# Neighbour-maximum phase: half-size adjacency buffer loaded in two halves, double-buffered running maxima, and the group merge deferred into the next group

A Trainium2 kernel in raw Bass, reviewed for correctness before it was run.

## The reference

~~~python
import numpy as np
import jax
import jax.numpy as jnp
def _softmax(x, axis=-1):
    return jax.nn.softmax(x, axis=axis)
def _gelu(x):
    return jax.nn.gelu(x, approximate=True)
def _silu(x):
    return jax.nn.silu(x)
def _sigmoid(x):
    return jax.nn.sigmoid(x)
def _layernorm(x, axis=-1, eps=1e-05):
    m = jnp.mean(x, axis=axis, keepdims=True)
    v = jnp.var(x, axis=axis, keepdims=True)
    return (x - m) / jnp.sqrt(v + eps)
def _scatter_add(tgt, idx, src, axis=0):
    return tgt.at[idx].add(src)
def _segment_sum(src, seg, n):
    return jax.ops.segment_sum(src, seg, n)
kernel_name = 'mk_adj_ffn_d1_adj_r2_e88384'
def setup_inputs(seed: int=0):
    np.random.seed(seed)
    _w = jnp.asarray
    def _rec_inputs():
        import jax
        import jax.numpy as jnp
        _gk = jax.random.key(seed)
        x = -0.0005146 + 1 * jax.random.normal(jax.random.fold_in(_gk, 1), (8, 1024, 128), jnp.float32)
        _a = jax.random.bernoulli(jax.random.fold_in(_gk, 2), 0.015625, (8, 1024, 1024))
        adj = _a.astype(jnp.int32)
        return (x, adj)
    x, adj = _rec_inputs()
    def _L0_gnn_setup():
        import jax, jax.numpy as jnp
        import numpy as np
        B, N, C, OUT, S = (4, 1024, 128, 128, 25)
        DENSITY = 0.008
        key = jax.random.key(seed)
        kA, kX, kW = jax.random.split(key, 3)
        A = jax.random.bernoulli(kA, DENSITY, (B, N, N)).astype(jnp.int32)
        X = jax.random.normal(kX, (B, N, C), dtype=jnp.float32)
        W = jax.random.normal(kW, (2 * C, OUT), dtype=jnp.float32) * np.float32(1.0 / np.sqrt(2 * C))
        b = jnp.zeros((OUT,), dtype=jnp.float32)
        return {'A': A, 'X': X, 'W': W, 'b': b}
    _L0_gnn_all = _L0_gnn_setup()
    _L0_gnn_in = {k: v for k, v in _L0_gnn_all.items() if k in ('W', 'b')}
    del _L0_gnn_all
    def _L0_ffn_setup():
        import jax, jax.numpy as jnp
        import numpy as np
        B, S, H, F, E, K = (8, 2048, 128, 256, 16, 2)
        EPS = 1e-05
        key = jax.random.key(seed)
        ks = jax.random.split(key, 9)
        sc = 0.02
        return {'x': jax.random.normal(ks[0], (B, S, H), dtype=jnp.float32), 'gate_w': jax.random.normal(ks[1], (H, E), dtype=jnp.float32) * sc, 'gate_b': jnp.zeros((E,), dtype=jnp.float32), 'w1': jax.random.normal(ks[2], (E, H, F), dtype=jnp.float32) * sc, 'b1': jnp.zeros((E, F), dtype=jnp.float32), 'w2': jax.random.normal(ks[3], (E, F, H), dtype=jnp.float32) * sc, 'b2': jnp.zeros((E, H), dtype=jnp.float32), 'gamma': jnp.ones((H,), dtype=jnp.float32), 'beta': jnp.zeros((H,), dtype=jnp.float32)}
    _L0_ffn_all = _L0_ffn_setup()
    _L0_ffn_in = {k: v for k, v in _L0_ffn_all.items() if k in ('gate_w', 'gate_b', 'w1', 'b1', 'w2', 'b2', 'gamma', 'beta')}
    del _L0_ffn_all
    return {'x': x, 'adj': adj, 'L0_gnn_W': _L0_gnn_in['W'], 'L0_gnn_b': _L0_gnn_in['b'], 'L0_ffn_gate_w': _L0_ffn_in['gate_w'], 'L0_ffn_gate_b': _L0_ffn_in['gate_b'], 'L0_ffn_w1': _L0_ffn_in['w1'], 'L0_ffn_b1': _L0_ffn_in['b1'], 'L0_ffn_w2': _L0_ffn_in['w2'], 'L0_ffn_b2': _L0_ffn_in['b2'], 'L0_ffn_gamma': _L0_ffn_in['gamma'], 'L0_ffn_beta': _L0_ffn_in['beta']}
def reference(x, adj, L0_gnn_W, L0_gnn_b, L0_ffn_gate_w, L0_ffn_gate_b, L0_ffn_w1, L0_ffn_b1, L0_ffn_w2, L0_ffn_b2, L0_ffn_gamma, L0_ffn_beta):
    import jax
    import jax.numpy as jnp
    def _L0_gnn_ref(A, X, W, b):
        import jax, jax.numpy as jnp
        import numpy as np
        B, N, C, OUT, S = (4, 1024, 128, 128, 25)
        DENSITY = 0.008
        mask = A != 0
        neg_inf = jnp.float32(-jnp.inf)
        pri = -jnp.arange(N, dtype=jnp.float32)
        scores = jnp.where(mask, pri, neg_inf)
        vals, idx = jax.lax.top_k(scores, S)
        valid = vals > neg_inf
        feats = jax.vmap(lambda x, i: x[i])(X, idx)
        feats = jnp.where(valid[..., None], feats, neg_inf)
        agg = feats.max(axis=2)
        degree = mask.sum(axis=-1)
        agg = jnp.where((degree <= S)[..., None], jnp.maximum(agg, 0.0), agg)
        h = jnp.concatenate([X, agg], axis=-1)
        out = jax.nn.relu(jnp.einsum('bnf,fo->bno', h, W) + b)
        return out
    def _L0_ffn_ref(x, gate_w, gate_b, w1, b1, w2, b2, gamma, beta):
        import jax, jax.numpy as jnp
        import numpy as np
        B, S, H, F, E, K = (8, 2048, 128, 256, 16, 2)
        EPS = 1e-05
        gate_logits = x @ gate_w + gate_b
        topk_vals, topk_idx = jax.lax.top_k(gate_logits, K)
        topk_w = jax.nn.softmax(topk_vals, axis=-1)
        h = jax.nn.relu(jnp.einsum('bsh,ehf->bsef', x, w1) + b1)
        expert_out = jnp.einsum('bsef,efh->bseh', h, w2) + b2
        sel = jnp.take_along_axis(expert_out, topk_idx[:, :, :, None], axis=2)
        moe = jnp.sum(topk_w[..., None] * sel, axis=2)
        y = x + moe
        mu = jnp.mean(y, axis=-1, keepdims=True)
        var = jnp.var(y, axis=-1, keepdims=True)
        return (y - mu) / jnp.sqrt(var + EPS) * gamma + beta
    x = x + _L0_gnn_ref(adj, _layernorm(x, axis=-1), L0_gnn_W, L0_gnn_b)
    x = x + _L0_ffn_ref(_layernorm(x, axis=-1), L0_ffn_gate_w, L0_ffn_gate_b, L0_ffn_w1, L0_ffn_b1, L0_ffn_w2, L0_ffn_b2, L0_ffn_gamma, L0_ffn_beta)
    return x
_drawn_inputs = setup_inputs
def setup_inputs(seed=0):
    import zlib
    import numpy as np
    out = dict(_drawn_inputs(seed))
    spreads = {'L0_gnn_b': (0.0, 0.1),
     'L0_ffn_gate_b': (0.0, 0.27),
     'L0_ffn_b1': (0.0, 0.8),
     'L0_ffn_b2': (0.0, 0.286),
     'L0_ffn_gamma': (1.0, 0.2),
     'L0_ffn_beta': (0.0, 0.1)}
    factors = {'L0_ffn_w1': 3.987, 'L0_ffn_w2': 3.149}
    for name, (base, spread) in spreads.items():
        noise = np.random.default_rng([zlib.crc32(name.encode()), seed]).standard_normal(out[name].shape)
        drawn = base * np.exp(spread * noise) if base else spread * noise
        out[name] = jnp.asarray(drawn.astype(out[name].dtype))
    for name, factor in factors.items():
        out[name] = (out[name] * factor).astype(out[name].dtype)
    return out
~~~

## The kernel before

This version passed the check below.

Parts that the change does not touch are left out, as marked.

~~~python
from contextlib import ExitStack
import numpy as np
import concourse.bass as bass
from concourse import mybir
F32 = mybir.dt.float32
F16 = mybir.dt.float16
I32 = mybir.dt.int32
U32 = mybir.dt.uint32
ALU = mybir.AluOpType
ACT = mybir.ActivationFunctionType
AX = mybir.AxisListType
P = 128
B, N, C = 8, 1024, 128
S = 25
E, F = 16, 256
FC = F // P
TILES = B * N // P
GT = 4
GROUPS = TILES // GT
GN = GT * P
BT = N // P
GB = BT // GT
ROWS = N + 1
EPS = 1e-5
LOWEST = -3.0e38
TOP = 8
ROUNDS = -(-(S + 1) // TOP)
RUNS = N // P
R, L = 5, 5
HIT = 64.0
DROP = 64.0
SCALE = 1024.0
PERIODS = R
PU = RUNS // 2 + 1
MIDDLE = PU // 2
UNITS = PERIODS * PU
MASKS = 2 * PERIODS
RING = 3
BANKS = [u % RING for u in range(UNITS - 1)] + [(UNITS - 1) % RING if (UNITS - 1) % RING else 1]
MASK_RING = 5
assert R == L and MASKS % MASK_RING == 0 and RUNS % 2 == 0 and S < HIT
def shape_constants():
    first = np.zeros((P, 2 * P), np.float32)
    first[:, :P] = np.eye(P)
    first[:, P:P + E] = np.arange(E)
    first[:, P + E:P + E + TILES] = (np.arange(TILES) // BT) * ROWS + N
    priority = np.broadcast_to((N - np.arange(N)).astype(np.float16), (P, N))
    count = np.triu(np.ones((P, P)))
# ... lines 49 to 51 left out
HALVES = 2
TR = HALVES * P
QUEUE = B * N + TR
MOE_TILES = 2 * B * N // TR + E
ROW_TILES = E * QUEUE // TR + 1
SLOTS = 4
AHEAD = 3
GB2 = 4
GRID_COLS = GT * E + 2 * TILES + MOE_TILES
CW = C + 1
NOWHERE = 2 * B * N
NOBODY = float(1 << 20)
assert NOWHERE + MOE_TILES * TR < NOBODY
assert QUEUE % TR == 0 and MOE_TILES % SLOTS == 0 and TR == 1 << (TR.bit_length() - 1)
def moe_constants():
    start = np.arange(E) * QUEUE
    grid = np.zeros((P, GRID_COLS), np.float32)
    grid[:, 0:GT * E] = np.tile(start, GT)
    token = (np.arange(TILES) * P).reshape(GROUPS, 1, GT) + np.arange(2).reshape(1, 2, 1) * B * N
    grid[:, GT * E:GT * E + 2 * TILES] = token.reshape(-1) + np.arange(P)[:, None]
    grid[:, GT * E + 2 * TILES:] = np.arange(MOE_TILES)
    before = np.stack([np.triu(np.ones((P, P)), 1), np.ones((P, P))], 1)
    nowhere = NOWHERE + np.arange(MOE_TILES * TR).reshape(MOE_TILES, P, HALVES).transpose(1, 0, 2)
# ... lines 75 to 79 left out
        order += [("all", b), ("run", b - 1)]
    order += [("run", RUNS - 1), ("degree", 0)]
    order += [("rest", b) for b in range(RUNS)] + [("rest_count", 0)]
    bank = {"all": lambda b: 0, "run": lambda b: 1, "degree": lambda b: 0,
            "rest": lambda b: (b + 1) % 2, "rest_count": lambda b: 1}
    return [(kind, b, bank[kind](b)) for kind, b in order]
ITEMS = ranking_items()
AT = {(kind, b): n for n, (kind, b, _) in enumerate(ITEMS)}
BEHIND = {}
EDGES_AT = (RUNS + 6, RUNS + 9)
for _kind, _b, _ in ITEMS:
    BEHIND[_kind, _b] = {"all": _b, "run": _b + 1, "degree": RUNS + 1, "rest": RUNS + 4 + _b,
                         "rest_count": 2 * RUNS + 4}[_kind]
assert max(BEHIND.values()) <= UNITS - PU
def build(nc, x, adj, adj_t, W, b, gate_w, gate_b, w1, b1, w2, b2, gamma, beta, small, priority, counting,
          moe_small, gate_consts, nowhere_rows, out):
    with ExitStack() as ctx:
        def sb(name, shape, dt=F32):
            return ctx.enter_context(nc.sbuf_tensor(name, shape, dt))
        const = sb("const", [P, 2 * P])
        eps = sb("eps", [P, 1])
        x_sb = sb("x_sb", [P, TILES, C])
        mean_sb = sb("mean_sb", [P, TILES, 2])
        rstd = sb("rstd", [P, TILES])
        flag = sb("flag", [P, 1], I32)
        weight_all = sb("weight_all", [P, 2, TILES])
        tile_row = sb("tile_row", [1, MOE_TILES], I32)
        tile_expert = sb("tile_expert", [1, MOE_TILES], I32)
        rows_in = nc.dram_tensor("rows_in", (ROW_TILES * TR, CW), F32).ap()
        chosen_rows = nc.dram_tensor("chosen_rows", (NOWHERE + MOE_TILES * TR, C), F32).ap()
        agg_T = sb("agg_T", [P, TILES * P])
        neighbour_maxima(nc, x, adj_t, small, counting, const, eps, x_sb, mean_sb, rstd, agg_T, flag)
        general_maxima(nc, adj, priority, const, x_sb, mean_sb, rstd, agg_T, flag)
        m_all = sb("m_all", [P, TILES, C])
        w1_sb = sb("w1_sb", [P, E, F])
        w2_sb = sb("w2_sb", [P, E, FC * C])
# ... lines 116 to 122 left out
        )
        tokens(nc, W, b, gate_w, gate_b, moe_small, gate_consts, x_sb, mean_sb, rstd, agg_T, m_all,
               weight_all, tile_row, tile_expert, rows_in, const, eps, expert_loads)
        experts(nc, nowhere_rows, w1_sb, b1_sb, w2_sb, b2_sb, const, tile_row, tile_expert, rows_in, chosen_rows)
        results(nc, gamma, beta, out, x_sb, m_all, weight_all, chosen_rows, eps)
    return nc
def neighbour_maxima(nc, x, adj_t, small, counting, const, eps, x_sb, mean_sb, rstd, agg_T, flag):
    with ExitStack() as ctx:
        def sb(name, shape, dt=F32):
            return ctx.enter_context(nc.sbuf_tensor(name, shape, dt))
        def ps(name, shape):
            return ctx.enter_context(nc.psum_tensor(name, shape, F32))
        def sem(name):
            return ctx.enter_context(nc.semaphore(name))
        cnt = sb("cnt", [P, 4, P], F16)
        COUNT, CODE, ALL, LESS = (cnt[:, k, :] for k in range(4))
# ... lines 139 to 142 left out
        nmv = sb("nmv", [P, BT, 2])
        std = sb("std", [P, TILES])
        n_scale = sb("n_scale", [P, TILES])
        n_shift = sb("n_shift", [P, TILES])
        n_next = sb("n_next", [P, BT, C])
        hi_next = sb("hi_next", [P, BT, C], F16)
        lo_next = sb("lo_next", [P, BT, C], F16)
        hi = sb("hi", [P, BT, C], F16)
        lo = sb("lo", [P, BT, C], F16)
        adj_sb = sb("adj_sb", [P, RUNS, GN], I32)
        edge = sb("edge", [P, RUNS, GN], F16)
        run_sum = sb("run_sum", [P, RUNS - 1, GN], F16)
        over = sb("over", [P, 2, GN], F16)
        code = sb("code", [P, 2, RUNS, GN], F16)
        rest = sb("rest", [P, RUNS, GN], F16)
        rest_code = sb("rest_code", [P, 2, RUNS, GN], F16)
        many = sb("many", [P, 2, GN], F16)
        mask = sb("mask", [P, MASK_RING, RUNS, GN], F16)
        best = sb("best", [P, 2, 2, GN])
        junk = sb("junk", [P, GN], F16)
        zero_flag = sb("zero_flag", [P, GROUPS])
        rest_flag = sb("rest_flag", [P, GROUPS])
        flags = sb("flags", [P, 2])
        rank_ps = [ps(f"rank_ps{k}", [P, GN]) for k in range(2)]
        unit_ps = [ps(f"unit_ps{k}", [P, 2, GN]) for k in range(RING)]
        small_in = sem("small_in")
        cnt_in = sem("cnt_in")
        x_in = [sem(f"x_in{k}") for k in range(2)]
        adj_in = sem("adj_in")
        pool_ready = sem("pool_ready")
        stat_steps = sem("stat_steps")
        var_ready = sem("var_ready")
        std_ready = sem("std_ready")
        scale_ready = sem("scale_ready")
        next_ready = sem("next_ready")
        next_steps = sem("next_steps")
        lo_ready = sem("lo_ready")
        parts_ready = sem("parts_ready")
        edge_ready = sem("edge_ready")
        edge_summed = sem("edge_summed")
        rest_ready = sem("rest_ready")
        rest_summed = sem("rest_summed")
        item_done = sem("item_done")
        item_read = sem("item_read")
        mask_ready = sem("mask_ready")
        unit_done = sem("unit_done")
        first_max = sem("first_max")
        unit_used = sem("unit_used")
        best_free = sem("best_free")
        best_merged = sem("best_merged")
        agg_ready = sem("agg_ready")
        flag_steps = sem("flag_steps")
        flags_summed = sem("flags_summed")
        NI = len(ITEMS)
        x_t = x.rearrange("b (t p) c -> p (b t) c", p=P)
        adj_g = adj_t.rearrange("q (k p) i -> q p k i", p=P)
        block = ctx.enter_context(nc.Block())
        @block.sync
        def _(sp):
            sp.dma_start(adj_sb[:], adj_g[0]).then_inc(adj_in, 16)
            sp.dma_start(cnt[:], counting).then_inc(cnt_in, 16)
            sp.dma_start(const[:], small).then_inc(small_in, 16)
            for k in range(4):
                tiles = slice(k * TILES // 4, (k + 1) * TILES // 4)
                sp.dma_start(x_sb[:, tiles, :], x_t[:, tiles, :]).then_inc(x_in[k // 2], 16)
            with sp.Fori(0, GROUPS - 1) as q:
                sp.wait_ge(edge_ready, q + 1)
                sp.dma_start(adj_sb[:], adj_g[q + 1]).then_inc(adj_in, 16)
        @block.gpsimd
        def _(pool):
            g = nc.gpsimd
            g.memset(eps[:], EPS).then_inc(pool_ready, 1)
            g.memset(beyond_s[:], -float(S)).then_inc(pool_ready, 1)
            g.memset(beyond_l[:], -float(L)).then_inc(pool_ready, 1)
            g.memset(ones_f[:], 1.0).then_inc(pool_ready, 1)
            def sums(q, src, ready, summed):
                dst = run_sum
                pool.wait_ge(ready, q + 1)
                for b in range(2, RUNS + 1):
                    if b > 2:
                        pool.wait_ge(summed, q * (RUNS - 1) + (b - 2))
                    before = src[:, 0, :] if b == 2 else dst[:, b - 3, :]
                    g.tensor_tensor(dst[:, b - 2, :], before, src[:, b - 1, :], ALU.add).then_inc(summed, 1)
            def low_part(gr):
                pool.wait_ge(next_ready, gr + 1)
                g.tensor_tensor(lo_next[:], n_next[:], hi_next[:], ALU.subtract).then_inc(lo_ready, 1)
            def prepare(q):
                if not (isinstance(q, int) and q == 0):
                    pool.wait_ge(item_done, q * NI)
                sums(q, edge, edge_ready, edge_summed)
                pool.wait_ge(item_done, q * NI + (AT["degree", 0] + 1))
                sums(q, rest, rest_ready, rest_summed)
            prepare(0)
            low_part(0)
            with pool.Fori(0, B - 1) as gr:
                prepare(gr * GB + 1)
                low_part(gr + 1)
                prepare(gr * GB + 2)
            prepare((B - 1) * GB + 1)
        def rank_item(pe, q, n):
# ... lines 243 to 247 left out
            if earlier:
                pe.wait_ge(item_read, q * NI + (earlier[-1] + 1))
            elif not (isinstance(q, int) and q == 0):
                last = max(k for k in range(NI) if ITEMS[k][2] == bank)
                pe.wait_ge(item_read, q * NI + (last + 1 - NI))
            if kind == "all":
                if b == 0:
                    pe.wait_ge(edge_ready, q + 1)
                if b >= 2:
                    pe.wait_ge(edge_summed, q * (RUNS - 1) + (b - 1))
                ins = t.matmul(dst, COUNT, edge[:, b, :], start=True, stop=(b == 0))
                if b > 0:
                    ins = t.matmul(dst, ALL, edge[:, 0, :] if b == 1 else run_sum[:, b - 2, :],
                                   start=False, stop=True)
            elif kind == "run":
                t.matmul(dst, CODE, edge[:, b, :], start=True, stop=False)
                pe.wait_ge(item_read, q * NI + (AT["all", b] + 1))
                ins = t.matmul(dst, LESS, over[:, b % 2, :], start=False, stop=True)
            elif kind == "degree":
                pe.wait_ge(edge_summed, q * (RUNS - 1) + (RUNS - 1))
# ... lines 268 to 287 left out
        def last_unit(k):
            return max(u for u in range(UNITS) if any(c == k for c, _ in slots_of(u)))
        @block.tensor
        def _(pe):
            t = nc.tensor
            pe.sem_inc(unit_done, UNITS)
            pe.wait_ge(cnt_in, 16)
            pe.wait_ge(pool_ready, 4)
            for n in range(NI):
                rank_item(pe, 0, n)
            def unit(q, gr, h, u):
                if u == 0 and h == 0:
                    pe.wait_ge(parts_ready, 2 * gr + 1)
                if u == MIDDLE and h == 0:
                    pe.wait_ge(parts_ready, 2 * gr + 2)
                same = [k for k in range(UNITS) if BANKS[k] == BANKS[u]]
                before = max(k + UNITS if k < u else k for k in same if k != u)
                pe.wait_ge(unit_used, q * UNITS + (before + 1))
                for s, (k, runs) in enumerate(slots_of(u)):
                    pe.wait_ge(mask_ready, q * MASKS + (k + 1))
                    for b in runs:
                        m = mask[:, k % MASK_RING, b, :]
                        dst = unit_ps[BANKS[u]][:, s, :]
                        t.matmul(dst, hi[:, b, :], m, start=(b == runs[0]), stop=False)
                        ins = t.matmul(dst, lo[:, b, :], m, start=False, stop=(b == runs[-1]))
                ins.then_inc(unit_done, 1)
            def group(q, gr, h, more):
                for u in range(UNITS):
                    unit(q, gr, h, u)
                    if more:
                        for n, (kind, b, _) in enumerate(ITEMS):
                            if BEHIND[kind, b] == u:
                                rank_item(pe, q + 1, n)
            with pe.Fori(0, B - 1) as gr:
                for h in range(GB):
                    group(gr * GB + h, gr, h, True)
            for h in range(GB):
                group((B - 1) * GB + h, B - 1, h, h == 0)
            pe.wait_ge(flag_steps, 2)
            t.matmul(rank_ps[0][:, 0:1], ones_f[:], flags[:, 0:1], start=True, stop=True).then_inc(flags_summed, 1)
        @block.scalar
        def _(act):
            s = nc.scalar
            act.wait_ge(pool_ready, 4)
            def item(q, h, n):
                kind, b, bank = ITEMS[n]
                src = rank_ps[bank][:]
                act.wait_ge(item_done, q * NI + (n + 1))
                if kind == "all":
                    ins = s.activation(over[:, b % 2, :], src, ACT.Relu, bias=beyond_s[:])
                elif kind == "run":
                    ins = s.copy(code[:, h, b, :], src)
                elif kind == "degree":
                    ins = s.activation(many[:, h, :], src, ACT.Relu, bias=beyond_s[:])
                elif kind == "rest":
                    ins = s.copy(rest_code[:, h, b, :], src)
                else:
                    column = slice(0, 1) if isinstance(q, int) and q == 0 else bass.ds(q, 1)
                    ins = s.activation(src, src, ACT.Relu, bias=beyond_l[:],
                                       accum_out=rest_flag[:, column])
                ins.then_inc(item_read, 1)
            def parts(gr):
                if not isinstance(gr, int):
                    act.wait_ge(parts_ready, 2 * gr)
                for t in range(BT):
                    col = bass.ds(gr * BT + t, 1)
                    ins = s.activation(n_next[:, t, :], x_sb[:, col, :], ACT.Identity,
                                       bias=n_shift[:, col], scale=n_scale[:, col])
                ins.then_inc(next_steps, 1)
                act.wait_ge(next_steps, gr + 1)
                s.copy(hi_next[:], n_next[:]).then_inc(next_ready, 1)
            def group(q, gr, h, more):
                ahead = [n for n, (kind, b, _) in enumerate(ITEMS) if BEHIND[kind, b] <= 1]
                if more:
                    for n in ahead:
                        item(q + 1, (h + 1) % 2, n)
                act.wait_ge(best_free, q + 1)
                act.wait_ge(unit_done, q * UNITS + (UNITS + 1))
                s.copy(best[:, 0, :, :], unit_ps[0][:]).then_inc(first_max, 1)
                if more:
                    for n in range(len(ahead), NI):
                        item(q + 1, (h + 1) % 2, n)
            for n in range(NI):
                item(0, 0, n)
            act.wait_ge(var_ready, 1)
            s.activation(std[:], mean_sb[:, :, 1], ACT.Sqrt, bias=eps[:]).then_inc(std_ready, 1)
            act.wait_ge(scale_ready, 1)
            parts(0)
            with act.Fori(0, B - 1) as gr:
                group(gr * GB, gr, 0, True)
                parts(gr + 1)
                group(gr * GB + 1, gr, 1, True)
            group((B - 1) * GB, B - 1, 0, True)
            group((B - 1) * GB + 1, B - 1, 1, False)
        @block.vector
        def _(dve):
            v = nc.vector
            def edges(q, half):
                if half == 0:
                    dve.wait_ge(adj_in, q * 16 + 16)
                runs = slice(half * RUNS // 2, (half + 1) * RUNS // 2)
                ins = v.tensor_scalar(edge[:, runs, :], adj_sb[:, runs, :], 0.0, None, ALU.not_equal)
                if half == 1:
                    ins.then_inc(edge_ready, 1)
            def rests(q, h):
                dve.wait_ge(item_read, q * NI + (AT["run", RUNS - 1] + 1))
                v.tensor_scalar(rest[:], code[:, h, :, :], HIT + R + 0.5, None,
                                ALU.is_gt).then_inc(rest_ready, 1)
            def statistics(first, last):
                with dve.Fori(first, last) as g:
                    dve.sem_clear(stat_steps)
                    for t in range(BT):
                        ins = v.bn_stats(nst[:, t, :], x_sb[:, bass.ds(g * BT + t, 1), :])
                    ins.then_inc(stat_steps, 1)
                    dve.wait_ge(stat_steps, 1)
# ... lines 403 to 409 left out
            edges(0, 1)
            dve.wait_ge(x_in[0], 2 * 16)
            statistics(0, B // 2)
            rests(0, 0)
            dve.wait_ge(x_in[1], 2 * 16)
            statistics(B // 2, B)
            v.engine_nop().then_inc(var_ready, 1)
            dve.wait_ge(std_ready, 1)
            v.reciprocal(rstd[:], std[:]).then_inc(stat_steps, 1)
            dve.wait_ge(stat_steps, 4)
            v.tensor_scalar(n_scale[:], rstd[:], SCALE, None, ALU.mult).then_inc(stat_steps, 1)
            dve.wait_ge(stat_steps, 5)
            v.scalar_tensor_tensor(n_shift[:], mean_sb[:, :, 0], -1.0, n_scale[:], ALU.mult,
                                   ALU.mult).then_inc(scale_ready, 1)
            dve.sem_inc(unit_used, UNITS)
            dve.sem_inc(best_free, 1)
            def take_parts(runs):
                v.tensor_copy(hi[:, runs, :], hi_next[:, runs, :])
                v.tensor_copy(lo[:, runs, :], lo_next[:, runs, :]).then_inc(parts_ready, 1)
            def build_mask(q, h, k):
                old = k - MASK_RING
                if old >= 0:
                    dve.wait_ge(unit_done, q * UNITS + (UNITS + last_unit(old) + 1))
                else:
                    dve.wait_ge(unit_done, q * UNITS + (last_unit(old + MASKS) + 1))
                src, rank = (rest_code if k % 2 else code), k // 2 + 1
                if k == 0:
                    dve.wait_ge(item_read, q * NI + (AT["run", RUNS - 1] + 1))
                if k == 1:
                    dve.wait_ge(item_read, q * NI + NI)
                v.tensor_scalar(mask[:, k % MASK_RING, :, :], src[:, h, :, :], HIT + rank, None,
                                ALU.is_equal).then_inc(mask_ready, 1)
            def use(q, u):
                if u == 0:
                    dve.wait_ge(first_max, q + 1)
                    dve.sem_inc(unit_used, 1)
                    return
                dve.wait_ge(unit_done, q * UNITS + (UNITS + u + 1))
                if u == 1:
                    v.tensor_copy(best[:, 1, :, :], unit_ps[BANKS[u]][:]).then_inc(unit_used, 1)
                    return
                dve.wait_ge(unit_used, q * UNITS + (UNITS + u - 1))
                n = len(slots_of(u))
                mine = best[:, u % 2, 0:n, :]
                v.tensor_tensor(mine, unit_ps[BANKS[u]][:, 0:n, :], mine, ALU.max).then_inc(unit_used, 1)
            def group(q, gr, h, more, edges_too, next_graph):
                for u in range(UNITS):
                    period, k = divmod(u, PU)
                    if more and u == RUNS + 2:
                        rests(q + 1, (h + 1) % 2)
                    if k == MIDDLE and period < PERIODS - 1:
                        build_mask(q, h, 2 * period + 2)
                        build_mask(q, h, 2 * period + 3)
                    if k == MIDDLE and period == PERIODS - 1 and more:
                        build_mask(q + 1, (h + 1) % 2, 0)
                        build_mask(q + 1, (h + 1) % 2, 1)
                    if edges_too and u in EDGES_AT:
                        dve.wait_ge(item_done, q * NI + (NI + AT["degree", 0] + 1))
                        edges(q + 2, EDGES_AT.index(u))
                    if next_graph and u == UNITS - 1:
                        dve.wait_ge(lo_ready, gr + 2)
                        dve.wait_ge(unit_done, q * UNITS + (UNITS + (UNITS - PU + MIDDLE) + 1))
                        take_parts(slice(0, RUNS // 2))
                    use(q, u)
                if next_graph:
                    take_parts(slice(RUNS // 2, RUNS))
                dve.wait_ge(unit_used, q * UNITS + 2 * UNITS)
                columns = bass.ds(q * GN, GN)
                v.tensor_tensor(best[:, 0, :, :], best[:, 0, :, :], best[:, 1, :, :],
                                ALU.max).then_inc(best_merged, 1)
                dve.wait_ge(best_merged, q + 1)
                v.tensor_tensor(agg_T[:, columns], best[:, 0, 0, :], best[:, 0, 1, :],
                                ALU.max).then_inc(agg_ready, 1)
                dve.wait_ge(agg_ready, q + 1)
                dve.sem_inc(best_free, 1)
                v.scalar_tensor_tensor(junk[:], agg_T[:, columns], 0.0, many[:, h, :], ALU.is_equal,
                                       ALU.mult, accum_out=zero_flag[:, bass.ds(q, 1)])
            dve.wait_ge(lo_ready, 1)
            take_parts(slice(0, RUNS // 2))
            take_parts(slice(RUNS // 2, RUNS))
            build_mask(0, 0, 0)
            build_mask(0, 0, 1)
            dve.wait_ge(item_done, NI)
            edges(1, 0)
            edges(1, 1)
            with dve.Fori(0, B - 1) as gr:
                group(gr * GB, gr, 0, True, True, False)
                group(gr * GB + 1, gr, 1, True, True, True)
            group((B - 1) * GB, B - 1, 0, True, False, False)
            group((B - 1) * GB + 1, B - 1, 1, False, False, False)
            dve.drain()
            dve.wait_ge(item_read, GROUPS * NI)
            v.tensor_tensor(zero_flag[:], zero_flag[:], rest_flag[:], ALU.add).then_inc(flag_steps, 1)
            dve.wait_ge(flag_steps, 1)
            v.reduce_max(flags[:, 0:1], zero_flag[:], AX.X).then_inc(flag_steps, 1)
            dve.wait_ge(flags_summed, 1)
            v.tensor_scalar(flag[:], rank_ps[0][:, 0:1], 0.5, None, ALU.is_gt)
def general_maxima(nc, adj, priority, const, x_sb, mean_sb, rstd, agg_T, flag):
    with ExitStack() as ctx:
        def sb(name, shape, dt=F32):
            return ctx.enter_context(nc.sbuf_tensor(name, shape, dt))
        def sem(name):
            return ctx.enter_context(nc.semaphore(name))
        ident = const[:, 0:P]
        none_row = const[:, P + E:P + E + TILES]
        table = nc.dram_tensor("gather_table", (B, ROWS, C), F32).ap()
        table_b = table[:, 0:N, :].rearrange("b (t p) c -> b t p c", p=P)
# ... lines 517 to 520 left out
        n_tile = sb("n_tile", [P, C])
        adj_tile = sb("adj_tile", [P, N], I32)
        score = sb("score", [P, N], F16)
        top = sb("top", [P, ROUNDS * TOP])
        nbr = sb("nbr", [P, S], I32)
        floor = sb("floor", [P, 1])
        got = sb("got", [P, S, C])
        most = sb("most", [P, C])
        tile_agg = sb("tile_agg", [P, C])
        turned = ctx.enter_context(nc.psum_tensor("gen_turned", [P, P], F32))
# ... lines 531 to 545 left out
        def _(sp):
            wanted = sp.value_load(flag[0:1, 0:1], min_val=0, max_val=1)
            with sp.If(wanted > 0):
                sp.dma_start(pri[:], priority).then_inc(pri_in, 16)
                sp.wait_ge(zero_made, 1)
                sp.dma_start(table[:, N, :], zrow[:]).then_inc(table_out, 16)
                with sp.Fori(0, B) as g:
                    for t in range(BT):
                        sp.wait_ge(n_made, g * BT + (t + 1))
                        sp.dma_start(table_b[g, t], n_tile[:]).then_inc(n_stored, 16)
                sp.wait_ge(n_stored, 16 * (TILES + 1))
                sp.wait_ge(table_out, 16)
                sp.sem_inc(table_out, 1)
# ... lines 559 to 584 left out
        def _(dve):
            v = nc.vector
            wanted = dve.value_load(flag[0:1, 0:1], min_val=0, max_val=1)
            with dve.If(wanted > 0):
                dve.sem_inc(n_stored, 16)
                with dve.Fori(0, TILES) as t:
                    tile = bass.ds(t, 1)
                    dve.wait_ge(n_stored, t * 16 + 16)
                    v.tensor_scalar(n_tile[:], x_sb[:, tile, :].rearrange("p a c -> p (a c)"),
                                    mean_sb[:, tile, 0], rstd[:, tile], ALU.subtract,
                                    ALU.mult).then_inc(n_made, 1)
                dve.wait_ge(pri_in, 16)
                with dve.Fori(0, TILES) as t:
# ... lines 598 to 610 left out
                    v.tensor_scalar(nbr[:], top[:, 0:S], -1.0, none_row[:, bass.ds(t, 1)],
                                    ALU.mult, ALU.add).then_inc(nbr_ready, 1)
                    after(v.tensor_scalar(floor[:], top[:, S:S + 1], 0.5, LOWEST, ALU.is_gt, ALU.mult))
                    dve.wait_ge(gathered, t * (16 * S) + 16 * S)
                    after(v.tensor_reduce(most[:], got[:].rearrange("p k c -> p c k"), AX.X, ALU.max))
                    after(v.tensor_scalar(most[:], most[:], floor[:], None, ALU.max))
                    v.tensor_scalar(tile_agg[:], most[:], SCALE, None, ALU.mult).then_inc(tile_ready, 1)
                    dve.wait_ge(tile_turned, t + 1)
                    v.tensor_copy(agg_T[:, bass.ds(t * P, P)], turned[:]).then_inc(tile_done, 1)
                    dve.wait_ge(tile_done, t + 1)
def tokens(nc, W, b, gate_w, gate_b, moe_small, gate_consts, x_sb, mean_sb, rstd, agg_T, m_all,
           weight_all, tile_row, tile_expert, rows_in, const, eps, expert_loads):
    with ExitStack() as ctx:
        def sb(name, shape, dt=F32):
            return ctx.enter_context(nc.sbuf_tensor(name, shape, dt))
        def ps(name, shape, dt=F32):
            return ctx.enter_context(nc.psum_tensor(name, shape, dt))
        def sem(name):
            return ctx.enter_context(nc.semaphore(name))
# ... lines 630 to 637 left out
        EARLIER, ALL = earlier[:, 0, :], earlier[:, 1, :]
# ... lines 639 to 712 left out
        CONST_LOADS = 6
# ... lines 714 to 740 left out
        LAGS = 6
# ... lines 742 to 756 left out
        def _(pool):
# ... lines 758 to 777 left out
            for h in range(2):
                pool.wait_ge(scattered[h], 16 * 2 * GT * (GROUPS // 2))
        @block.vector
        def _(dve):
# ... lines 782 to 857 left out
            def stage_place(it, k):
# ... lines 859 to 861 left out
                if not (isinstance(i, int) and i < 2):
                    dve.wait_ge(scattered[h], half * (16 * 2 * GT))
                dve.wait_ge(place_ready, i + 1)
                v.tensor_tensor(place[:], place_ps[h][:], queue_start, ALU.add).then_inc(place_steps, 1)
                dve.wait_ge(place_steps, 1)
                v.tensor_tensor(picked[:].rearrange("p c a e -> p c (a e)"),
                                chosen[:, these, :].rearrange("p (c a) e -> p c (a e)", c=2),
                                place[:].rearrange("p a e -> p (a e)").unsqueeze(1).to_broadcast([P, 2, GT * E]),
                                ALU.mult).then_inc(place_steps, 1)
                dve.wait_ge(place_steps, 2)
                v.tensor_reduce(placef[:], picked[:].rearrange("p c a e -> p (c a) e"), AX.X,
# ... lines 873 to 923 left out
        def _(act):
            s = nc.scalar
            def step(it, k):
                if exists(it, k, 1):
# ... lines 928 to 932 left out
                    act.wait_ge(nT_turned, i + 1)
                    s.copy(nT[:, h, :, :], turned[:]).then_inc(nT_ready, 1)
                if exists(it, k, 3):
                    i, h, _ = place_of(it, k, 3)
                    if not (isinstance(i, int) and i < 2):
                        act.wait_ge(logit_ready, i - 1)
                    act.wait_ge(m_turned, i + 1)
                    s.copy(mT[:, h, :, :], m_turned_ps[:]).then_inc(mT_ready, 1)
                if exists(it, k, 2):
                    i, h, _ = place_of(it, k, 2)
                    act.wait_ge(x1_stats, i + 1)
                    s.activation(sd[:, h, :], mv[:, h, :, 1], ACT.Sqrt, bias=eps[:]).then_inc(x1_std, 1)
                if exists(it, k, 3):
                    i, h, _ = place_of(it, k, 3)
                    act.wait_ge(m_ready, i + 1)
                    s.copy(m_all[:, bass.ds(i * GT, GT), :], m[:, h, :, :]).then_inc(m_kept, 1)
                if exists(it, k, 5):
                    i, h, half = place_of(it, k, 5)
                    act.wait_ge(m_kept, i + 1)
                    if not (isinstance(i, int) and i < 2):
                        act.wait_ge(scattered[h], half * (16 * 2 * GT))
                    for c in range(2):
                        s.copy(send[:, h, c, :, 0:C], m_all[:, bass.ds(i * GT, GT), :])
                    s.copy(send[:, h, :, :, C],
                           row_numbers[:, bass.ds(i * (2 * GT), 2 * GT)].rearrange("p (c a) -> p c a", c=2)).then_inc(sent_ready, 1)
            stages(act, step)
            act.wait_ge(gap_ready, GROUPS)
            s.activation(eg[:], gap[:], ACT.Exp).then_inc(exp_ready, 1)
            clear_tails(act, 1)
        @block.tensor
        def _(pe):
# ... lines 964 to 1018 left out
            stages(pe, step)
            pe.wait_ge(run_ready, GROUPS + 1)
            pe.wait_ge(slot_ready, GROUPS)
            t.matmul(place_ps[0][:, 0, :], ALL, run[:, GROUPS, :], start=True, stop=True).then_inc(counted, 1)
def experts(nc, nowhere_rows, w1_sb, b1_sb, w2_sb, b2_sb, const, tile_row, tile_expert, rows_in, chosen_rows):
    with ExitStack() as ctx:
        def sb(name, shape, dt=F32):
            return ctx.enter_context(nc.sbuf_tensor(name, shape, dt))
        def ps(name, shape):
            return ctx.enter_context(nc.psum_tensor(name, shape, F32))
        def sem(name):
            return ctx.enter_context(nc.semaphore(name))
# ... lines 1031 to 1057 left out
        LAST = 3
# ... lines 1059 to 1077 left out
        def _(sp):
            def load(it, k, lag):
                tile = tile_of(it, k, lag)
                if tile is None:
# ... lines 1082 to 1084 left out
                if not (isinstance(tile, int) and tile < SLOTS):
                    sp.wait_ge(target_ready, tile - SLOTS + 1)
                sp.dma_start(x_in[:, slot, :, :], tiles_in[row]).then_inc(loaded[slot], 16)
            sp.dma_start(nowhere[:], nowhere_rows).then_inc(nowhere_in, 16)
            for tile in range(AHEAD):
# ... lines 1090 to 1151 left out
        def _(act):
            s = nc.scalar
            def step(it, k):
                if (tile := tile_of(it, k, 0)) is not None:
                    act.wait_ge(x_turned, tile + 1)
                    s.copy(xT[:, k % 2, :, :], xT_ps[k % 2][:]).then_inc(xT_ready, 1)
                if (tile := tile_of(it, k, 2)) is not None:
                    par = (k - 2) % 2
# ... lines 1160 to 1190 left out
def results(nc, gamma, beta, out, x_sb, m_all, weight_all, chosen_rows, eps):
    with ExitStack() as ctx:
        def sb(name, shape, dt=F32):
            return ctx.enter_context(nc.sbuf_tensor(name, shape, dt))
        def sem(name):
            return ctx.enter_context(nc.semaphore(name))
# ... lines 1197 to 1266 left out
        def _(act):
# ... lines 1268 to 1289 left out
            for h in range(2):
                act.wait_ge(out_stored[h], 16 * (GROUPS // 2 + 1))
        @block.vector
        def _(dve):
# ... lines 1294 to 1316 left out
            def stage_scales(it, k):
# ... lines 1318 to 1323 left out
                v.scalar_tensor_tensor(shift[:, h, :], mv[:, h, :, 0], -1.0, rs[:, h, :], ALU.mult,
                                       ALU.mult).then_inc(scales_ready, 1)
            def stage_gamma(it, k):
                i, h = it * GB2 + (k - 2), k % 2
# ... lines 1328 to 1330 left out
                v.tensor_tensor(zg[:, h, :, :], z[:, h, :, :], gamma_sb[:].unsqueeze(1).to_broadcast([P, GT, C]),
                                ALU.mult).then_inc(zg_ready, 1)
            def step(it, k):
                if exists(it, k, 0):
# ... lines 1335 to 1341 left out
INPUTS = ("x", "adj", "L0_gnn_W", "L0_gnn_b", "L0_ffn_gate_w", "L0_ffn_gate_b", "L0_ffn_w1", "L0_ffn_b1",
          "L0_ffn_w2", "L0_ffn_b2", "L0_ffn_gamma", "L0_ffn_beta")
def kernel(**inputs):
# ... lines 1345 to 1352 left out
    args = [nc.dram_tensor(f"in_{k}", v.shape, mybir.dt.from_np(v.dtype), kind="ExternalInput").ap()
            for k, v in laid.items()]
    out = nc.dram_tensor("out", (B, N, C), F32, kind="ExternalOutput").ap()
# ... lines 1356 to 1359 left out
~~~

## The change

The change removes the stall at the end of each group, where the Vector engine waited for its last maxima before merging them and releasing `best`. `best` gets one slot per group parity, and `merge(q - 1, ...)` now runs at unit 2 of group q, so the next group's first units can already proceed. The SBUF for the second slot comes from halving `adj_sb`, which SP fills in two halves handed over through `half_taken` and `edge_ready`. A new semaphore, `flagged`, protects `many`, which is now read later.

~~~diff
--- before.py
+++ after.py
@@ -85,9 +85,9 @@
     return [(kind, b, bank[kind](b)) for kind, b in order]
 ITEMS = ranking_items()
 AT = {(kind, b): n for n, (kind, b, _) in enumerate(ITEMS)}
 BEHIND = {}
-EDGES_AT = (RUNS + 6, RUNS + 9)
+EDGES_AT = (RUNS + 3, RUNS + 10)
 for _kind, _b, _ in ITEMS:
     BEHIND[_kind, _b] = {"all": _b, "run": _b + 1, "degree": RUNS + 1, "rest": RUNS + 4 + _b,
                          "rest_count": 2 * RUNS + 4}[_kind]
 assert max(BEHIND.values()) <= UNITS - PU
@@ -148,18 +148,18 @@
         hi_next = sb("hi_next", [P, BT, C], F16)
         lo_next = sb("lo_next", [P, BT, C], F16)
         hi = sb("hi", [P, BT, C], F16)
         lo = sb("lo", [P, BT, C], F16)
-        adj_sb = sb("adj_sb", [P, RUNS, GN], I32)
+        adj_sb = sb("adj_sb", [P, RUNS // 2, GN], I32)
         edge = sb("edge", [P, RUNS, GN], F16)
         run_sum = sb("run_sum", [P, RUNS - 1, GN], F16)
         over = sb("over", [P, 2, GN], F16)
         code = sb("code", [P, 2, RUNS, GN], F16)
         rest = sb("rest", [P, RUNS, GN], F16)
         rest_code = sb("rest_code", [P, 2, RUNS, GN], F16)
         many = sb("many", [P, 2, GN], F16)
         mask = sb("mask", [P, MASK_RING, RUNS, GN], F16)
-        best = sb("best", [P, 2, 2, GN])
+        best = sb("best", [P, 2, 2, 2, GN])
         junk = sb("junk", [P, GN], F16)
         zero_flag = sb("zero_flag", [P, GROUPS])
         rest_flag = sb("rest_flag", [P, GROUPS])
         flags = sb("flags", [P, 2])
@@ -168,8 +168,9 @@
         small_in = sem("small_in")
         cnt_in = sem("cnt_in")
         x_in = [sem(f"x_in{k}") for k in range(2)]
         adj_in = sem("adj_in")
+        half_taken = sem("half_taken")
         pool_ready = sem("pool_ready")
         stat_steps = sem("stat_steps")
         var_ready = sem("var_ready")
         std_ready = sem("std_ready")
@@ -190,25 +191,36 @@
         unit_used = sem("unit_used")
         best_free = sem("best_free")
         best_merged = sem("best_merged")
         agg_ready = sem("agg_ready")
+        flagged = sem("flagged")
         flag_steps = sem("flag_steps")
         flags_summed = sem("flags_summed")
         NI = len(ITEMS)
         x_t = x.rearrange("b (t p) c -> p (b t) c", p=P)
         adj_g = adj_t.rearrange("q (k p) i -> q p k i", p=P)
         block = ctx.enter_context(nc.Block())
         @block.sync
         def _(sp):
-            sp.dma_start(adj_sb[:], adj_g[0]).then_inc(adj_in, 16)
+            def load(q, half):
+                runs = slice(half * RUNS // 2, (half + 1) * RUNS // 2)
+                sp.dma_start(adj_sb[:], adj_g[q][:, runs, :]).then_inc(adj_in, 16)
+            def load_x(k):
+                tiles = slice(k * TILES // 4, (k + 1) * TILES // 4)
+                sp.dma_start(x_sb[:, tiles, :], x_t[:, tiles, :]).then_inc(x_in[k // 2], 16)
+            load(0, 0)
             sp.dma_start(cnt[:], counting).then_inc(cnt_in, 16)
             sp.dma_start(const[:], small).then_inc(small_in, 16)
-            for k in range(4):
-                tiles = slice(k * TILES // 4, (k + 1) * TILES // 4)
-                sp.dma_start(x_sb[:, tiles, :], x_t[:, tiles, :]).then_inc(x_in[k // 2], 16)
+            load_x(0)
+            sp.wait_ge(half_taken, 1)
+            load(0, 1)
+            for k in range(1, 4):
+                load_x(k)
             with sp.Fori(0, GROUPS - 1) as q:
                 sp.wait_ge(edge_ready, q + 1)
-                sp.dma_start(adj_sb[:], adj_g[q + 1]).then_inc(adj_in, 16)
+                load(q + 1, 0)
+                sp.wait_ge(half_taken, q + 2)
+                load(q + 1, 1)
         @block.gpsimd
         def _(pool):
             g = nc.gpsimd
             g.memset(eps[:], EPS).then_inc(pool_ready, 1)
@@ -337,8 +349,10 @@
                     ins = s.activation(over[:, b % 2, :], src, ACT.Relu, bias=beyond_s[:])
                 elif kind == "run":
                     ins = s.copy(code[:, h, b, :], src)
                 elif kind == "degree":
+                    if not (isinstance(q, int) and q == 0):
+                        act.wait_ge(flagged, q)
                     ins = s.activation(many[:, h, :], src, ACT.Relu, bias=beyond_s[:])
                 elif kind == "rest":
                     ins = s.copy(rest_code[:, h, b, :], src)
                 else:
@@ -362,9 +376,9 @@
                     for n in ahead:
                         item(q + 1, (h + 1) % 2, n)
                 act.wait_ge(best_free, q + 1)
                 act.wait_ge(unit_done, q * UNITS + (UNITS + 1))
-                s.copy(best[:, 0, :, :], unit_ps[0][:]).then_inc(first_max, 1)
+                s.copy(best[:, h, 0, :, :], unit_ps[0][:]).then_inc(first_max, 1)
                 if more:
                     for n in range(len(ahead), NI):
                         item(q + 1, (h + 1) % 2, n)
             for n in range(NI):
@@ -382,14 +396,12 @@
         @block.vector
         def _(dve):
             v = nc.vector
             def edges(q, half):
-                if half == 0:
-                    dve.wait_ge(adj_in, q * 16 + 16)
+                dve.wait_ge(adj_in, q * 32 + 16 * (half + 1))
                 runs = slice(half * RUNS // 2, (half + 1) * RUNS // 2)
-                ins = v.tensor_scalar(edge[:, runs, :], adj_sb[:, runs, :], 0.0, None, ALU.not_equal)
-                if half == 1:
-                    ins.then_inc(edge_ready, 1)
+                ins = v.tensor_scalar(edge[:, runs, :], adj_sb[:], 0.0, None, ALU.not_equal)
+                ins.then_inc(edge_ready if half else half_taken, 1)
             def rests(q, h):
                 dve.wait_ge(item_read, q * NI + (AT["run", RUNS - 1] + 1))
                 v.tensor_scalar(rest[:], code[:, h, :, :], HIT + R + 0.5, None,
                                 ALU.is_gt).then_inc(rest_ready, 1)
@@ -421,9 +433,10 @@
             dve.wait_ge(stat_steps, 5)
             v.scalar_tensor_tensor(n_shift[:], mean_sb[:, :, 0], -1.0, n_scale[:], ALU.mult,
                                    ALU.mult).then_inc(scale_ready, 1)
             dve.sem_inc(unit_used, UNITS)
-            dve.sem_inc(best_free, 1)
+            dve.sem_inc(best_free, 2)
+            dve.sem_inc(flagged, 1)
             def take_parts(runs):
                 v.tensor_copy(hi[:, runs, :], hi_next[:, runs, :])
                 v.tensor_copy(lo[:, runs, :], lo_next[:, runs, :]).then_inc(parts_ready, 1)
             def build_mask(q, h, k):
@@ -438,24 +451,26 @@
                 if k == 1:
                     dve.wait_ge(item_read, q * NI + NI)
                 v.tensor_scalar(mask[:, k % MASK_RING, :, :], src[:, h, :, :], HIT + rank, None,
                                 ALU.is_equal).then_inc(mask_ready, 1)
-            def use(q, u):
+            def use(q, h, u):
                 if u == 0:
                     dve.wait_ge(first_max, q + 1)
                     dve.sem_inc(unit_used, 1)
                     return
                 dve.wait_ge(unit_done, q * UNITS + (UNITS + u + 1))
                 if u == 1:
-                    v.tensor_copy(best[:, 1, :, :], unit_ps[BANKS[u]][:]).then_inc(unit_used, 1)
+                    v.tensor_copy(best[:, h, 1, :, :], unit_ps[BANKS[u]][:]).then_inc(unit_used, 1)
                     return
                 dve.wait_ge(unit_used, q * UNITS + (UNITS + u - 1))
                 n = len(slots_of(u))
-                mine = best[:, u % 2, 0:n, :]
+                mine = best[:, h, u % 2, 0:n, :]
                 v.tensor_tensor(mine, unit_ps[BANKS[u]][:, 0:n, :], mine, ALU.max).then_inc(unit_used, 1)
             def group(q, gr, h, more, edges_too, next_graph):
                 for u in range(UNITS):
                     period, k = divmod(u, PU)
+                    if u == 2 and not (isinstance(q, int) and q == 0):
+                        merge(q - 1, (h + 1) % 2)
                     if more and u == RUNS + 2:
                         rests(q + 1, (h + 1) % 2)
                     if k == MIDDLE and period < PERIODS - 1:
                         build_mask(q, h, 2 * period + 2)
@@ -469,35 +484,39 @@
                     if next_graph and u == UNITS - 1:
                         dve.wait_ge(lo_ready, gr + 2)
                         dve.wait_ge(unit_done, q * UNITS + (UNITS + (UNITS - PU + MIDDLE) + 1))
                         take_parts(slice(0, RUNS // 2))
-                    use(q, u)
+                    use(q, h, u)
                 if next_graph:
                     take_parts(slice(RUNS // 2, RUNS))
+            def merge(q, h):
                 dve.wait_ge(unit_used, q * UNITS + 2 * UNITS)
                 columns = bass.ds(q * GN, GN)
-                v.tensor_tensor(best[:, 0, :, :], best[:, 0, :, :], best[:, 1, :, :],
-                                ALU.max).then_inc(best_merged, 1)
+                both = best[:, h, 0, :, :]
+                v.tensor_tensor(both, both, best[:, h, 1, :, :], ALU.max).then_inc(best_merged, 1)
                 dve.wait_ge(best_merged, q + 1)
-                v.tensor_tensor(agg_T[:, columns], best[:, 0, 0, :], best[:, 0, 1, :],
+                v.tensor_tensor(agg_T[:, columns], best[:, h, 0, 0, :], best[:, h, 0, 1, :],
                                 ALU.max).then_inc(agg_ready, 1)
                 dve.wait_ge(agg_ready, q + 1)
                 dve.sem_inc(best_free, 1)
                 v.scalar_tensor_tensor(junk[:], agg_T[:, columns], 0.0, many[:, h, :], ALU.is_equal,
-                                       ALU.mult, accum_out=zero_flag[:, bass.ds(q, 1)])
+                                       ALU.mult, accum_out=zero_flag[:, bass.ds(q, 1)]).then_inc(flagged, 1)
             dve.wait_ge(lo_ready, 1)
             take_parts(slice(0, RUNS // 2))
             take_parts(slice(RUNS // 2, RUNS))
             build_mask(0, 0, 0)
             build_mask(0, 0, 1)
             dve.wait_ge(item_done, NI)
             edges(1, 0)
             edges(1, 1)
-            with dve.Fori(0, B - 1) as gr:
+            group(0, 0, 0, True, True, False)
+            group(1, 0, 1, True, True, True)
+            with dve.Fori(1, B - 1) as gr:
                 group(gr * GB, gr, 0, True, True, False)
                 group(gr * GB + 1, gr, 1, True, True, True)
             group((B - 1) * GB, B - 1, 0, True, False, False)
             group((B - 1) * GB + 1, B - 1, 1, False, False, False)
+            merge(GROUPS - 1, 1)
             dve.drain()
             dve.wait_ge(item_read, GROUPS * NI)
             v.tensor_tensor(zero_flag[:], zero_flag[:], rest_flag[:], ALU.add).then_inc(flag_steps, 1)
             dve.wait_ge(flag_steps, 1)
~~~

## The check

The check is the build for the chip, then a run in the instruction-level simulator with its race detector on. The run must end, and the outputs must be finite and agree with the reference within bounds. The ways it can end:

A. it passes
B. a data race: two accesses to the same memory (SBUF, PSUM or DRAM) that nothing orders, a PSUM bank conflict among them
C. a semaphore race: a wait that different increments can meet, or an increment or clear that is not ordered with a wait and can change what the wait sees
D. deadlock or hang: instructions wait on each other for ever, whether the build finds the cycle, the simulator stops, or the run times out
E. NaN or inf turns up in an output or on the way
F. wrong values: finite, but they differ from the reference by more than the check allows
G. a read of memory that was never written or still holds another tile's data, or an access out of bounds
H. the build refuses the kernel: no space, an operand or instruction that the hardware rules do not allow, or a check of the builder such as low-precision accumulation
I. the chip stops the program with an error

## The review, before the run

Constants: RUNS 8, PU 5, UNITS 25, GROUPS 16. `BANKS[24]` is 1, because 24 % 3 is 0.

**Space.** `adj_sb` falls from 16 to 8 KiB per partition and `best` grows from 8 to 16 KiB, so the net is zero. Two semaphores are added.

**adj_sb.** Every load adds 16, and `edges(q, half)` waits for `q * 32 + 16 * (half + 1)`. Load (q,1) waits for `half_taken` q+1, which `edges(q, 0)` gives. Load (q+1,0) waits for `edge_ready` q+1. At most one load is in flight, so `adj_in` is unambiguous. The last wait is `half_taken` 16, given by `edges(15, 0)`. At start-up, `edges(0, 0)` needs only the first load, so SP's wait before `load(0, 1)` cannot lock.

**edge.** Both halves still wait for the degree item of q+1, which itself waits for all Pool sums. PE issues that item behind unit 9, and DVE now asks at units 11 and 18. There is no cycle.

**best.** `best_free` starts at 2, and ACT's wait for q+1 therefore means merge(q-2) is done, which had the same slot. DVE's write of `best[:, h, 1]` follows merge(q-2), whose reads were waited for through `best_merged` and `agg_ready`. Safe.

**many.** `flagged` starts at 1, so `wait_ge(flagged, q)` means merge(q-2) has read the slot. That merge runs at unit 2 of group q-1, before ACT needs it. Safe.

**Merge coverage.** Groups 1 to 15 merge 0 to 14, and the explicit call merges 15 before the drain. With `Fori(1, B - 1)`, `q - 1` stays positive.

**unit_used is the least trusted place.** It is raised by completions of DVE engine instructions and, for unit 0, by `dve.sem_inc(unit_used, 1)`. The PSUM page of the Trainium skill says semaphore operations run on the sequencer, which waits for earlier instructions only to be dispatched, not completed. Formerly the merge's `dve.wait_ge(unit_used, q * UNITS + 2 * UNITS)` stood between the last `use` of one group and this increment. Now it comes after it.

For q up to 14 another path restores the order. ACT handles the `ahead` items before its copy. Item ("all", 1) follows PE unit (q,1), and that unit waited for 25q+25, which is use(q-1, 24). Hence `first_max`, and the `sem_inc` after it, follow that use.

In group 15 `more` is False, so there are no ahead items. `first_max` 16 then needs only unit (15,0), which waits for 15*25+22 = 397. PE's preceding unit (14,24) waits only for use(14, 22), value 398. Uses (14,23) and (14,24) should raise the count to 399 and 400, and the `sem_inc` to 401. Nothing orders the `sem_inc` after use (14,24).

Two waits for 400 follow: PE unit (15,1), which overwrites bank 1 that use (14,24) reads, and merge(14), which reads `best[:, 0, 0]` that use (14,24) writes. Both can be met by 399 plus the `sem_inc`.

By timing the order probably holds. After use (14,22), DVE needs two maxima of about 1.2 µs each. Meanwhile PE does two units and ACT copies 1024 columns, about 3 µs in all. Values should therefore be right. A detector that works from ordering rather than arrival times would object. The existing `v.engine_nop().then_inc(var_ready, 1)` suggests a bare `sem_inc` does not count as completion.

**Numerics and shapes.** The maxima are the same operations on the same data, and the slices match: `adj_sb[:]` is [P,4,512], as is `edge[:, runs, :]`.

Chances: A 35%, B 8%, C 49%, D 2%, E 0.5%, F 2%, G 1%, H 2%, I 0.5%.

Forecast: C

## The result

The version failed with a semaphore race.

~~~text
SemaphoreRace: DVE (I-3372) increments semaphore 124:unit_used from 400 to 401 and is not ordered after PE (I-1662)'s wait for it >= 400, which can be met by DVE (I-3367) (incremented it to 399), DVE (I-3370) (incremented it to 400) and also by DVE (I-3367) (incremented it to 399) and this update: on hardware the wait may pass after either.
~~~

## The repair

A later version passed the same check. Against the failing version:

~~~diff
--- before.py
+++ after.py
@@ -448,18 +448,19 @@
                 src, rank = (rest_code if k % 2 else code), k // 2 + 1
                 if k == 0:
                     dve.wait_ge(item_read, q * NI + (AT["run", RUNS - 1] + 1))
                 if k == 1:
                     dve.wait_ge(item_read, q * NI + NI)
                 v.tensor_scalar(mask[:, k % MASK_RING, :, :], src[:, h, :, :], HIT + rank, None,
                                 ALU.is_equal).then_inc(mask_ready, 1)
             def use(q, h, u):
                 if u == 0:
+                    dve.wait_ge(unit_used, q * UNITS + UNITS)
                     dve.wait_ge(first_max, q + 1)
                     dve.sem_inc(unit_used, 1)
                     return
                 dve.wait_ge(unit_done, q * UNITS + (UNITS + u + 1))
                 if u == 1:
                     v.tensor_copy(best[:, h, 1, :, :], unit_ps[BANKS[u]][:]).then_inc(unit_used, 1)
                     return
                 dve.wait_ge(unit_used, q * UNITS + (UNITS + u - 1))
                 n = len(slots_of(u))
~~~

## Why

**The counts.** `dve.sem_inc(unit_used, UNITS)` starts `unit_used` at 25. Use u of group q raises it to 25q + 25 + u + 1. So 399 is use (14,23), 400 is use (14,24), and the step from 400 to 401 is `dve.sem_inc(unit_used, 1)` in use (15,0). These are I-3367, I-3370 and I-3372 in the message.

On PE, `pe.wait_ge(unit_used, q * UNITS + (before + 1))` asks for 400 in one place only. For unit (15,1), bank 1 is shared with unit 24, so `before` is 24 and the wait is 375 + 25. It should mean that use (14,24) has finished with bank 1.

**Two kinds of increment.** Uses 1 to 24 attach theirs to a Vector instruction, so it lands on completion. Use 0 has only a bare `sem_inc`, because ACT made the copy. Before it stands only `dve.wait_ge(first_max, q + 1)`, which says nothing about use (14,24).

**The order of events.**
1. Use (14,24) is issued after a wait for 398, so the count may still be 398 or 399.
2. `first_max` 16 needs unit (15,0). That unit waits for 397, and PE's preceding unit (14,24) waits for 398.
3. ACT copies, and `sem_inc` may add its one while use (14,24) is in flight.
4. The count reads 400 as 399 plus this update, and PE's wait passes.

That is the alternative the message gives.

**Why group 15.** In groups 0 to 14, `more` is true on PE and ACT. ACT first handles the `ahead` items. PE issues the last of these after unit (q,1), whose wait for 25q + 25 has passed by then. `first_max`, and so the `sem_inc`, follow that wait. In group 15 `more` is false and this path is missing.

**Why the earlier version passed.** The merge ended each group and began with `dve.wait_ge(unit_used, q * UNITS + 2 * UNITS)`, which is 400 for q = 14. DVE therefore saw all 400 before use (15,0) could add one. Moving the merge to `if u == 2` put that wait after the bare increment. The merge's own wait for 400 was weakened in the same way: by the counts it too could be met by 399 plus the `sem_inc`, so it no longer showed that use (14,24) had written `best[:, 0, 0]`.

**The repair.** The one added line, `dve.wait_ge(unit_used, q * UNITS + UNITS)`, waits for 400 when q = 15, ahead of the `sem_inc`. Only the completions of uses (14,23) and (14,24) can then bring the count from 398 to 400. The bare increment of group 15 then goes from 400 to 401, and PE's wait has one meaning.

It is a cure and not a silencing, since it enforces the missing completion order, and it makes the merge's wait sound as well. It cannot lock: the uses it waits for are earlier on DVE, and for q = 0 the opening increment already supplies 25. The merge stays at unit 2, so the deferral is kept.

**Not involved.** The halves of `adj_sb`, `half_taken`, `flagged`, the second slot of `best`, `EDGES_AT` and the peeled first trip stay unchanged in the version that passed.

**Not settled.** No run shows whether the values of the failing version were right. The cost of the added wait was not measured.

## On a chip

It could do harm: by the PSUM page of the Trainium skill, the sequencer lets a semaphore operation run once earlier instructions are dispatched, so PE could overwrite `unit_ps[1]` while use (14,24) still reads it. That page says such an overlap raises a collision error and mostly gives the reader wrong data; by the semaphore counts alone, the merge could also read `best` too early, though use (15,1) stands between the two in DVE's in-order queue. Whether the timing ever allows it is not shown, since use (14,24) has the time of unit (15,0) and ACT's copy in which to finish.

## The review in hindsight

The review was right in cause, place and letter. The deciding step was to treat the two sources of `unit_used` as different in kind, and then to ask what stood between the last `use` of one group and the bare `sem_inc`: "Formerly the merge's `dve.wait_ge(unit_used, q * UNITS + 2 * UNITS)` stood between the last `use` of one group and this increment. Now it comes after it."

It then did not stop at the steady loop. It found the path through the `ahead` items that protects groups 0 to 14, saw that it vanishes when `more` is False, and counted 399, 400 and 401 for group 15. The message carries the same three numbers.

One part rested on less. "By timing the order probably holds" took both maxima at full width, although `slots_of`, which sets each unit's width, is left out. The forecast did not depend on it, because the detector judges order and not arrival times.

## What to carry to other kernels

When a wait is moved later, list every increment of the same semaphore that it used to precede, and check each wait value that those increments can now help to reach. An increment made by the sequencer does not by itself say that earlier engine instructions have finished, so where it shares a counter with earlier completion increments of the same engine, put a wait for the count that those must reach, or an explicit drain of that engine, before it. Work out the last trip separately: a path through another engine's look-ahead work may order everything until that work stops.
